# A change to a kernel

A Trainium2 kernel in raw Bass. Each change is traced through the code before it is run; then its result is given, and at the end why.

## The inputs

From the reference program:

~~~python
kernel_name = 'mk_decoder_postln_d2_seqx_r4_0d7c41'
~~~

The reference program's inputs, by name, type and shape:

~~~text
x: float32 [4, 512, 256]
ctx_1024: float32 [4, 1601, 256]
mask_BxS2_bk0: bool [4, 1601]
L0_attn_Wqkv: float32 [256, 768]
L0_attn_bqkv: float32 [768]
L0_attn_Wout: float32 [256, 256]
L0_attn_bout: float32 [256]
L0_attn_omega: float32 [2, 16, 16, 32]
L0_attn_quad_nodes: float32 [2]
L0_attn_quad_weights: float32 [2]
L0_xattn_W: float32 [256, 512]
L0_xattn_b: float32 [256]
L0_ffn_Wr: float32 [256, 8]
L0_ffn_br: float32 [8]
L0_ffn_ln_g: float32 [256]
L0_ffn_ln_b: float32 [256]
L0_ffn_W1: float32 [8, 256, 1024]
L0_ffn_b1: float32 [8, 1024]
L0_ffn_W2: float32 [8, 1024, 256]
L0_ffn_b2: float32 [8, 256]
L1_attn_in_proj_weight: float32 [3072, 256]
L1_attn_in_proj_bias: float32 [3072]
L1_attn_out_proj_weight: float32 [256, 1024]
L1_attn_out_proj_bias: float32 [256]
L1_xattn_kv_gate: float32 []
L1_xattn_gamma_media: float32 [256]
L1_xattn_beta_media: float32 [256]
L1_xattn_gamma_lat: float32 [256]
L1_xattn_beta_lat: float32 [256]
L1_xattn_Wq: float32 [256, 512]
L1_xattn_Wk: float32 [256, 512]
L1_xattn_Wv: float32 [256, 512]
L1_xattn_Wout: float32 [512, 256]
L1_ffn_gate_w: float32 [256, 8]
L1_ffn_w1: float32 [8, 256, 1024]
L1_ffn_b1: float32 [8, 1024]
L1_ffn_w2: float32 [8, 1024, 256]
L1_ffn_b2: float32 [8, 256]
~~~

## The kernel

This version passes the check below. Parts that the changes do not touch are left out, as marked.

~~~python
from contextlib import ExitStack
import numpy as np
import concourse.bass as bass
from concourse import mybir
F32 = mybir.dt.float32
F32R = mybir.dt.float32r
I32 = mybir.dt.int32
U32 = mybir.dt.uint32
U8 = mybir.dt.uint8
ALU = mybir.AluOpType
ACT = mybir.ActivationFunctionType
AX_X = mybir.AxisListType.X
P = 128
B, S, D = 4, 512, 256
KD = D // P
J = S // P
T = B * J
# ... lines 18 to 22 left out
E, F = 8, 1024
KF = F // P
def each(eng, go, pace, it):
    eng.wait_ge(go, it)
    eng.sem_inc(pace, 1)
def ends(eng, ended):
    eng.drain().then_inc(ended, 1)
def turn(sp, ended, go, pace, it, sems):
    sp.wait_ge(ended, it * 4)
    sp.sem_inc(pace, 1)
# ... lines 33 to 37 left out
    sp.sem_inc(go, 1)
def layer0_attention(nc, sc, g):
    ctx = ExitStack()
    with ctx:
        def sb(name, shape, dt=F32):
            return ctx.enter_context(nc.sbuf_tensor(name, shape, dt))
        loop_sems = []
        def sem(name, kept=False):
            s = ctx.enter_context(nc.semaphore(name))
            if not kept:
                loop_sems.append(s)
            return s
        PS = g["PS"]
        ident, X, LG = g["ident"], g["X"], g["LG"]
# ... lines 52 to 64 left out
        xT = sb("xT", [P, KD, S])
# ... lines 66 to 98 left out
        w_loaded = sem("a_w_loaded", True)
# ... lines 100 to 106 left out
        pace = sem("a_pace", True)
# ... lines 108 to 156 left out
        def _(sp):
            sp.dma_start(wqkv[:], g["L0_attn_Wqkv"]).then_inc(wqkv_loaded, 16)
            sp.dma_start(xT[:], g["xT"][0]).then_inc(xT_loaded, 16)
            sp.dma_start(bqkv[:], g["L0_attn_bqkv"]).then_inc(wqkv_loaded, 16)
            sp.dma_start(ctxT[:], g["ctxT"][0]).then_inc(ctx_loaded, 16)
            for dst, src in ((omega, g["L0_attn_omega"]),
# ... lines 163 to 165 left out
                sp.dma_start(dst[:], src).then_inc(w_loaded, 16)
            sp.dma_start(X[:], g["x"]).then_inc(x_loaded, 16)
            sp.sem_inc(go, 1)
            with sp.Fori(1, B + 1) as it:
                each(sp, go, pace, it)
                sp.wait_ge(cbc_ready, 1)
                sp.dma_start(ctxT[:], g["ctxT"][bass.ds(it, 1)].rearrange("o p k s -> p (o k) s"))\
                    .then_inc(ctx_loaded, 16)
                sp.wait_ge(qkv_done, J)
                sp.dma_start(xT[:], g["xT"][bass.ds(it, 1)].rearrange("o p k s -> p (o k) s"))\
                    .then_inc(xT_loaded, 16)
                turn(sp, ended, go, pace, it, loop_sems)
# ... lines 178 to 181 left out
        def _(pool):
# ... lines 183 to 193 left out
            pool.wait_ge(w_loaded, 16 * 9)
# ... lines 195 to 200 left out
            with pool.Fori(1, B + 1) as it:
                each(pool, go, pace, it)
                n[0] = 0
                nc.gpsimd.tensor_tensor(xres[:], X[:, bass.ds(it * J - J, J), :],
                                        bout[:, None, :].to_broadcast([P, J, D]), ALU.add).then_inc(xres_ready, 1)
                for s in range(J + 1):
                    if s < J:
                        pool.wait_ge(mv1_ready, s + 1)
                        link(nc.gpsimd.tensor_scalar(ve[:, 0:1], mv[:, 0, 1:2], LN_EPS, None, ALU.add))
                        nc.gpsimd.tensor_tensor(rs[:, 0:1], ve[:, 0:1], g["mhalf"][:], ALU.pow).then_inc(rs1_ready, 1)
                    if s >= 1:
                        pool.wait_ge(mv2_ready, s)
                        link(nc.gpsimd.tensor_scalar(ve[:, 1:2], mv[:, 1, 1:2], LN_EPS, None, ALU.add))
# ... lines 214 to 216 left out
        def _(act):
            act.wait_ge(consts, 8)
            with act.Fori(1, B + 1) as it:
                each(act, go, pace, it)
                for j in range(J + 3):
# ... lines 222 to 229 left out
                    if j >= 3:
                        at = j - 3
                        act.wait_ge(qkT_done, at + 1)
                        nc.scalar.copy(qkT[:, :, at * P:(at + 1) * P],
                                       PS[:, 4 + at % 2, :].rearrange("p (c n) -> p c n", c=4)).then_inc(qkT_ready, 1)
                for f in range(2 * PAIRS0):
# ... lines 236 to 239 left out
                    nc.scalar.activation(fe[:, f % 4, :], PS[:, f % 4, :], ACT.Exp, bias=fscale[:, 1:2],
                                         scale=fscale[:, 0:1]).then_inc(feat_exp, 1)
                for p in range(PAIRS0):
                    act.wait_ge(kfR_done, p + 1)
                    nc.scalar.copy(kfR[:, :, p, :],
                                   PS[:, 4 + p % 2, 0:(J - 1) * P].rearrange("p (j n) -> p j n", n=P))\
                        .then_inc(kfR_ready, 1)
                def turned(dst, bank, done, used, ready, s):
                    act.wait_ge(done, s + 1)
                    if s >= 1:
                        act.wait_ge(used, s)
                    nc.scalar.copy(dst[:], PS[:, bank, 0:D].rearrange("p (k n) -> p k n", k=KD)).then_inc(ready, 1)
                for s in range(J + 2):
                    if 0 <= s - 1 < J:
                        turned(oT, 4, oT_done, proj_done, oT_ready, s - 1)
                    if 0 <= s - 2 < J:
                        turned(x2T, 2, x2T_done, lg_done, x2T_ready, s - 2)
                    if 0 <= s - 1 < J:
                        turned(x1T, 5, x1T_done, part_done, x1T_ready, s - 1)
                act.wait_ge(x2_ready, J)
                nc.scalar.copy(X[:, bass.ds(it * J - J, J), :], x2[:])
                act.wait_ge(lg_ready, J)
                nc.scalar.copy(LG[:, bass.ds(it * J - J, J), :], lgs[:])
                ends(act, ended)
        @block.vector
        def _(dve):
# ... lines 266 to 272 left out
            with dve.Fori(1, B + 1) as it:
                each(dve, go, pace, it)
                n[0] = 0
                dve.wait_ge(ctx_loaded, 16 * it)
                dve.sem_inc(pace, 1)
# ... lines 278 to 282 left out
                def add_bias(j):
                    dve.wait_ge(qkv_done, j + 1)
                    u = PS[:, 2 * (j % 2):2 * (j % 2) + 2, :].rearrange("p b n -> p (b n)")
                    nc.vector.tensor_tensor(qk[:, j, :], u[:, 0:2 * D], bqkv[:, 0:2 * D], ALU.add).then_inc(qk_ready, 1)
                    nc.vector.tensor_tensor(v1[:, j, :, 0:HD0],
                                            u[:, 2 * D:3 * D].rearrange("p (h d) -> p h d", d=HD0),
                                            bqkv[:, 2 * D:3 * D].rearrange("p (h d) -> p h d", d=HD0),
                                            ALU.add).then_inc(v_ready, 1)
# ... lines 291 to 309 left out
                nc.vector.tensor_tensor(pb[:], PS[:, 7, 0:D], bx[:], ALU.add).then_inc(pb_ready, 1)
# ... lines 311 to 330 left out
                def add_state(s):
# ... lines 332 to 336 left out
                    else:
                        dve.wait_ge(state_ready, s)
                        ins = nc.vector.tensor_tensor(state[:], new, state[:], ALU.add)
# ... lines 340 to 349 left out
                def residual(s, i, done, add, r, ready, mv_ready):
# ... lines 351 to 353 left out
                    nc.vector.tensor_tensor(r[:], PS[:, 3, D * i:D * i + D], add, ALU.add).then_inc(ready, 1)
# ... lines 355 to 361 left out
                for s in range(J + 2):
# ... lines 363 to 377 left out
                    if 0 <= s - 1 < J:
                        norm(s - 1, 0, rs1_ready, r1, x1[:, s - 1, :], x1_ready)
                        dve.wait_ge(x1_ready, s)
                        nc.vector.tensor_tensor(x1pb[:], x1[:, s - 1, :], pb[:], ALU.add).then_inc(x1pb_ready, 1)
# ... lines 382 to 385 left out
                    if 0 <= s - 2 < J:
                        dve.wait_ge(lg_done, s - 1)
                        nc.vector.tensor_tensor(lgs[:, s - 2, :], PS[:, 2, D:D + E], brt[:], ALU.add)\
# ... lines 389 to 391 left out
        def _(pe):
            pe.wait_ge(wqkv_loaded, 32)
            pe.wait_ge(g["consts"], g["n_consts"])
            with pe.Fori(1, B + 1) as it:
                each(pe, go, pace, it)
                pe.wait_ge(xT_loaded, 16 * it)
                pe.sem_inc(pace, 1)
                def qkv(j):
                    if j >= 2:
                        pe.wait_ge(v_ready, j - 1)
                    for half, cols in ((0, 2 * D), (1, D)):
                        for k in range(KD):
                            mm = nc.tensor.matmul(PS[:, 2 * (j % 2) + half, 0:cols], xT[:, k, j * P:(j + 1) * P],
# ... lines 405 to 407 left out
                def turn_qk(j):
# ... lines 409 to 411 left out
                    for c in range(4):
                        mm = nc.tensor.transpose(PS[:, 4 + j % 2, c * P:(c + 1) * P], qk[:, j, c * P:(c + 1) * P],
                                                 ident[:])
# ... lines 415 to 417 left out
                pe.wait_ge(w_loaded, 16 * 9)
# ... lines 419 to 433 left out
                for p in range(PAIRS0):
# ... lines 435 to 437 left out
                    for j in range(J - 1):
                        mm = nc.tensor.transpose(PS[:, 4 + p % 2, j * P:(j + 1) * P], kfT[:, p, j * P:(j + 1) * P], ident[:])
# ... lines 440 to 476 left out
                def turn_rows(s, src, bank, ready, used, done):
# ... lines 478 to 482 left out
                    for k in range(KD):
                        mm = nc.tensor.transpose(PS[:, bank, k * P:(k + 1) * P], src[:, k * P:(k + 1) * P], ident[:])
# ... lines 485 to 520 left out
                        weigh(s, 3)
                    if s < J - 1:
                        new_state(s)
                    if second:
                        pe.wait_ge(x2T_ready, s - 1)
                        for k in range(KD):
                            mm = nc.tensor.matmul(PS[:, 2, D:D + E], x2T[:, k, :], wr[:, k, :],
                                                  start=(k == 0), stop=(k == KD - 1))
                        mm.then_inc(lg_done, 1)
                ends(pe, ended)
def tiles_of(choices):
    return choices * T + E - 1
def experts(nc, top, g, layer):
    C = layer + 1
    TC = T * C
    NT = tiles_of(C)
    xs, ys = g["xs%d" % layer], g["ys%d" % layer]
    PS, X, LG, ident, ones = g["PS"], g["X"], g["LG"], g["ident"], g["ones"]
    ctx = ExitStack()
    with ctx:
        def sb(name, shape, dt=F32):
# ... lines 542 to 548 stand in the diff
        slot = sb("slot", [P, TC], I32)
        tile_expert = sb("tile_expert", [P, NT + 2], I32)
        gates = sb("gates", [P, T, C])
# ... lines 552 to 564 stand in the diff
    NT = tiles_of(C)
    xs = g["xs%d" % layer]
    PS, X, LG, ones = g["PS"], g["X"], g["LG"], g["ones"]
    ctx = ExitStack()
    with ctx:
        def sb(name, shape, dt=F32):
            return ctx.enter_context(nc.sbuf_tensor("d%d_%s" % (layer, name), shape, dt))
        def sem(name):
            return ctx.enter_context(nc.semaphore("d%d_%s" % (layer, name)))
        before = sb("before", [P, P])
        iota = sb("iota", [P, NT + 2], I32)
        iotaf = sb("iotaf", [P, NT + 2])
        less = sb("less", [P, E])
        again = sb("again", [P, E, TC])
        lg2 = sb("lg2", [P, T, E])
        top = sb("top", [P, C, T])
        eq = sb("eq", [P, T, E])
        cand = sb("cand", [P, T, E])
        low = sb("low", [P, T])
        oh = sb("oh", [P, T, C, E])
        ex = sb("ex", [P, T, E])
# ... lines 586 to 595 left out
        past = sb("past", [P, NT + 2, E])
        tef = sb("tef", [P, NT + 2])
# ... lines 598 to 609 left out
        rows = xn if layer == 0 else X
        block = ctx.enter_context(nc.Block())
        @block.sync
        def _(sp):
# ... lines 614 to 616 left out
            sp.dma_start(b1[:], g["L%d_ffn_b1" % layer]).then_inc(b_loaded, 16)
            sp.dma_start(b2[:], g["L%d_ffn_b2" % layer]).then_inc(b_loaded, 16)
        @block.gpsimd
        def _(pool):
# ... lines 621 to 624 left out
            nc.gpsimd.iota(iota[:], [[1, NT + 2]], base=0, channel_multiplier=0).then_inc(consts, 1)
# ... lines 626 to 631 left out
            if layer == 0:
                pool.wait_ge(stats_ready, T)
                nc.gpsimd.tensor_scalar(rs[:], mv[:, :, 1], LN_EPS, None, ALU.add).then_inc(rs_ready, 1)
# ... lines 635 to 638 left out
            for t in range(T):
                if layer == 0:
                    pool.wait_ge(xn_ready, t + 1)
                for c in range(C):
                    n = t * C + c
                    pool.indirect_dma_start(out=xs[:, :], out_offset=bass.IndirectOffsetOnAxis(ap=slot[:, n:n + 1].bitcast(U32), axis=0),
                                            in_=rows[:, t, :], in_offset=None).then_inc(scattered, 16)
# ... lines 646 to 654 left out
        def _(dve):
# ... lines 656 to 661 left out
            link(nc.vector.tensor_scalar(less[:], iotaf[:, 0:E], -100.0, None, ALU.add))
            for c in range(C):
                src = LG if c == 0 else lg2
                link(nc.vector.reduce_max(top[:, c, :], src[:], AX_X))
                link(nc.vector.tensor_tensor(eq[:], src[:], top[:, c, :, None].to_broadcast([P, T, E]), ALU.is_equal))
                link(nc.vector.tensor_scalar(cand[:], eq[:], -100.0, None, ALU.mult))
                link(nc.vector.tensor_tensor(cand[:], cand[:], iotaf[:, None, 0:E].to_broadcast([P, T, E]), ALU.add))
# ... lines 669 to 671 left out
                if c < C - 1:
                    link(ins)
                    link(nc.vector.tensor_scalar(lg2[:], oh[:, :, c, :], -1e30, None, ALU.mult))
                    link(nc.vector.tensor_tensor(lg2[:], lg2[:], LG[:], ALU.add))
# ... lines 676 to 689 left out
            if C == 1:
                link(nc.vector.reduce_sum(gd[:], ex[:], AX_X))
                link(nc.vector.reciprocal(gates[:, :, 0], gd[:]))
            else:
                link(nc.vector.tensor_scalar(low[:], gd[:], 1.0, None, ALU.add))
                link(nc.vector.reciprocal(gates[:, :, 0], low[:]))
                link(nc.vector.tensor_tensor(gates[:, :, 1], gates[:, :, 0], gd[:], ALU.mult))
# ... lines 697 to 700 left out
            link(nc.vector.tensor_tensor_scan(flat(cum), flat(again), flat(tot), 0.0, ALU.mult, ALU.add))
# ... lines 702 to 705 left out
            link(nc.vector.tensor_tensor_scan(tend[:], ones[:, 0:E], ntile[:], 0.0, ALU.mult, ALU.add))
# ... lines 707 to 709 left out
            link(nc.vector.tensor_tensor(base[:], base[:], row0[:, :, None].to_broadcast([P, E, TC]), ALU.add))
            link(nc.vector.tensor_tensor(at[:], PS[:, 0, 0:TC * E].rearrange("p (n e) -> p n e", e=E),
                                         base[:].rearrange("p e n -> p n e"), ALU.add))
            link(nc.vector.tensor_tensor(at[:], at[:], oh[:].rearrange("p t c e -> p (t c) e"), ALU.mult))
            link(nc.vector.reduce_sum(slotf[:], at[:], AX_X))
            nc.vector.tensor_copy(slot[:], slotf[:]).then_inc(slot_ready, 1)
            if layer == 0:
                dve.wait_ge(rs_ready, 2)
                dve.wait_ge(ln_loaded, 32)
                for t in range(T):
                    link(nc.vector.tensor_scalar(xn[:, t, :], X[:, t, :], mv[:, t, 0:1], rs[:, t:t + 1],
                                                 ALU.subtract, ALU.mult))
                    link(nc.vector.tensor_tensor(xn[:, t, :], xn[:, t, :], lng[:], ALU.mult))
                    nc.vector.tensor_tensor(xn[:, t, :], xn[:, t, :], lnb[:], ALU.add).then_inc(xn_ready, 1)
            link(nc.vector.tensor_tensor(past[:], iotaf[:, :, None].to_broadcast([P, NT + 2, E]),
                                         tend[:, None, :].to_broadcast([P, NT + 2, E]), ALU.is_ge))
            link(nc.vector.reduce_sum(tef[:], past[:], AX_X))
            link(nc.vector.tensor_scalar(tef[:], tef[:], float(E - 1), None, ALU.min))
            link(nc.vector.tensor_copy(tile_expert[:], tef[:]))
        @block.tensor
        def _(pe):
            pe.wait_ge(oh_ready, 1)
            pe.wait_ge(consts, 2)
            flat = oh[:].rearrange("p t c e -> p (t c e)")
            nc.tensor.matmul(PS[:, 0, 0:TC * E], before[:], flat, start=True, stop=True)
            nc.tensor.matmul(PS[:, 1, 0:TC * E], ones[:], flat, start=True, stop=True).then_inc(counted, 1)
def multiply(nc, g, layer, w1, w2, b1, b2, tile_expert, load_expert, w_loaded, b_loaded):
    C = layer + 1
# ... lines 738 to 866 stand in the diff
    GROUP = 4
    LAG = 3 - C
    ctx = ExitStack()
    with ctx:
        def sb(name, shape, dt=F32):
            return ctx.enter_context(nc.sbuf_tensor("c%d_%s" % (layer, name), shape, dt))
        def sem(name):
            return ctx.enter_context(nc.semaphore("c%d_%s" % (layer, name)))
        yg = room[:, 0:T * C * D].rearrange("p (t c d) -> p t c d", t=T, c=C)
        bn, mv, ve, rs = sb("bn", [P, T, 6]), sb("mv", [P, T, 2]), sb("ve", [P, T]), sb("rs", [P, T])
        gathered = [sem("gathered%d" % i) for i in range(T // GROUP)]
        chain, stats_ready, rs_ready = sem("chain"), sem("stats_ready"), sem("rs_ready")
        ve_ready = sem("ve_ready")
        x_ready, stored = sem("x_ready"), sem("stored")
        block = ctx.enter_context(nc.Block())
        @block.sync
        def _(sp):
            if layer == 1:
                for q in range(T // GROUP):
                    sp.wait_ge(x_ready, q + 1)
                    at = slice(q * GROUP, (q + 1) * GROUP)
# ... lines 888 to 890 left out
        def _(pool):
            for q in range(T // GROUP + LAG):
                if q < T // GROUP:
                    for n in range(q * GROUP * C, (q + 1) * GROUP * C):
                        pool.indirect_dma_start(out=yg[:, n // C, n % C, :], out_offset=None, in_=ys[:, :],
                                                in_offset=bass.IndirectOffsetOnAxis(ap=slot[:, n:n + 1].bitcast(U32), axis=0))\
                            .then_inc(gathered[q], 16)
                if q >= LAG:
                    at = slice((q - LAG) * GROUP, (q - LAG + 1) * GROUP)
                    pool.wait_ge(stats_ready, q - LAG + 1)
                    nc.gpsimd.tensor_scalar(ve[:, at], mv[:, at, 1], LN_EPS, None, ALU.add).then_inc(ve_ready, 1)
# ... lines 902 to 905 left out
        def _(dve):
# ... lines 907 to 911 left out
            for q in range(T // GROUP + LAG):
                if q < T // GROUP:
                    dve.wait_ge(gathered[q], 16 * GROUP * C)
                    tiles = range(q * GROUP, (q + 1) * GROUP)
                    for c in range(C):
                        for t in tiles:
                            ins = nc.vector.scalar_tensor_tensor(X[:, t, :], yg[:, t, c, :], gates[:, t, c:c + 1],
                                                                 X[:, t, :], ALU.mult, ALU.add)
# ... lines 920 to 938 left out
def layer1_weights(nc, ctx, g):
    w = g["l1_w"] = ctx.enter_context(nc.sbuf_tensor("l1_w", [P, KD, 3 * P1], F32))
    wo = g["l1_wo"] = ctx.enter_context(nc.sbuf_tensor("l1_wo", [P, KF, D], F32))
    loaded = g["l1_loaded"] = ctx.enter_context(nc.semaphore("l1_w_loaded"))
    bias = g["l1_bias"] = ctx.enter_context(nc.sbuf_tensor("l1_bias", [3, NB1], BF16))
    ones3 = g["l1_ones3"] = ctx.enter_context(nc.sbuf_tensor("l1_ones3", [3, P], BF16))
    b_loaded = ctx.enter_context(nc.semaphore("l1_b_loaded"))
    sent = g["l1_bias_sent"] = ctx.enter_context(nc.semaphore("l1_bias_sent"))
    def prepare(pool, chain):
# ... lines 948 to 959 left out
        for i, part in enumerate((first, second, first)):
# ... lines 961 to 963 left out
            pool.dma_start(bias[i:i + 1, :], part).then_inc(sent, 16)
# ... lines 965 to 971 left out
        for k in range(0, KF, 4):
            pool.dma_start(wo[:, k:k + 4, :], g["L1_attn_wo"][:, k:k + 4, :]).then_inc(loaded, 16)
        g["l1_loads"] = 3 * KD + KF // 4
    g["l1_prepare"] = prepare
def layer1_attention(nc, top, g):
    ctx = ExitStack()
    with ctx:
        def sb(name, shape, dt=F32):
            return ctx.enter_context(nc.sbuf_tensor("l1_" + name, shape, dt))
        def sem(name):
            return ctx.enter_context(nc.semaphore("l1_" + name))
        PS, X, ident = g["PS"], g["X"], g["ident"]
        w, wo, w_loaded = g["l1_w"], g["l1_wo"], g["l1_loaded"]
        RING, PB, OB = 4, 4, 6
        bias, ones3, bias_sent = g["l1_bias"], g["l1_ones3"], g["l1_bias_sent"]
        xT = sb("xT", [P, B, KD, P])
# ... lines 988 to 993 left out
        oT = sb("oT", [P, 2, KF, P])
# ... lines 995 to 1018 left out
        def rstd(pool, grp):
            pool.wait_ge(mv_ready, (grp + 1) * B)
            nc.gpsimd.tensor_scalar(ve[:], mv[:, :, 1], LN_EPS, None, ALU.add).then_inc(rs_ready, 1)
# ... lines 1022 to 1054 left out
        def _(act):
            def move(grp, u):
                n = grp * USES + u
                act.wait_ge(ring_done, n + 1)
                if u < TURNED:
                    dst = xT[:, 2 * u:2 * u + 2].rearrange("p s k n -> p (s k n)")
# ... lines 1061 to 1065 left out
                nc.scalar.copy(dst, PS[:, n % RING, :]).then_inc(ring_free, 1)
            for u in range(USES):
                move(0, u)
            for grp in range(J):
# ... lines 1070 to 1075 left out
                for s in range(B):
# ... lines 1077 to 1080 left out
                    nc.scalar.copy(oT[:, s % 2].rearrange("p c n -> p (c n)"),
                                   PS[:, OB:OB + 2, :].rearrange("p b n -> p (b n)")).then_inc(oT_ready, 1)
        @block.vector
        def _(dve):
# ... lines 1085 to 1091 left out
            def residual(grp, s):
                if s == 0:
                    dve.wait_ge(proj_done, (grp + 1) * B)
                nc.vector.tensor_tensor(r[:, s, :], PS[:, PB + s // 2, (s % 2) * D:(s % 2 + 1) * D], tile(s, grp), ALU.add)\
# ... lines 1096 to 1115 left out
            for grp in range(J):
# ... lines 1117 to 1143 left out
                for s in range(B):
# ... lines 1145 to 1149 left out
                    link(nc.vector.tensor_tensor(o[:, s, :], o[:, s, :], prod[:, 0, :], ALU.add))
                    dve.wait_ge(pp_ready, at + 1)
                    nc.vector.tensor_tensor(o[:, s, :], o[:, s, :], pp[:, 0, :], ALU.add).then_inc(third_added, 1)
                    dve.wait_ge(third_added, grp * B + s + 1)
                    dve.wait_ge(pp_ready, at + 2)
                    nc.vector.tensor_tensor(o[:, s, :], o[:, s, :], pp[:, 1, :], ALU.add).then_inc(o_ready, 1)
# ... lines 1156 to 1160 left out
        def _(pe):
            def fill(grp, u):
# ... lines 1163 to 1166 left out
                if u < TURNED:
                    for i in range(2):
                        for k in range(KD):
                            mm = nc.tensor.transpose(bank[:, (i * KD + k) * P:(i * KD + k + 1) * P],
                                                     tile(2 * u + i, grp)[:, k * P:(k + 1) * P], ident[:])
                else:
# ... lines 1173 to 1176 left out
                    nc.tensor.matmul(bank, ones3[:], bias[:, at], start=True, stop=False)
                    for k in range(KD):
                        mm = nc.tensor.matmul(bank, xT[:, s, k, :], w[:, k, at], start=False, stop=(k == KD - 1))
                mm.then_inc(ring_done, 1)
            def turn_out(grp, s):
# ... lines 1182 to 1185 left out
                for c in range(KF):
                    mm = nc.tensor.transpose(PS[:, OB + c // 4, (c % 4) * P:(c % 4 + 1) * P],
                                             o[:, s, c * P:(c + 1) * P], ident[:])
                mm.then_inc(oT_done, 1)
            def project(grp, s):
# ... lines 1191 to 1194 left out
                nc.tensor.matmul(out, ones3[:], bias[:, 3 * P1:NB1], start=True, stop=False)
                for c in range(KF):
                    mm = nc.tensor.matmul(out, oT[:, s % 2, c, :], wo[:, c, :], start=False, stop=(c == KF - 1))
                mm.then_inc(proj_done, 1)
            pe.wait_ge(w_loaded, 16 * g["l1_loads"])
# ... lines 1200 to 1213 left out
def layer1_cross(nc, top, g):
# ... lines 1215 to 1228 left out
    RING, TB, AVB = 4, 4, 6
    ctx = ExitStack()
    with ctx:
        def sb(name, shape, dt=F32):
            return ctx.enter_context(nc.sbuf_tensor("x_" + name, shape, dt))
        loop_sems = []
        def sem(name, kept=False):
            s = ctx.enter_context(nc.semaphore("x_" + name))
            if not kept:
                loop_sems.append(s)
            return s
        PS, X, LG, ident = g["PS"], g["X"], g["LG"], g["ident"]
# ... lines 1241 to 1276 left out
        w_loaded, ended, go, pace = sem("w_loaded", True), sem("ended", True), sem("go", True), sem("pace", True)
# ... lines 1278 to 1319 left out
        USE = {use: n for n, use in enumerate(use for u, g in STEPS for use in ring_uses(u, g))}
# ... lines 1321 to 1337 left out
        def _(sp):
# ... lines 1339 to 1343 left out
            for dst, src in ((wv, "L1_xattn_Wv"), (wo, "L1_xattn_Wout"),
                             (wg, "L1_ffn_gate"), (cols, "L1_xattn_cols")):
                sp.dma_start(dst[:], g[src]).then_inc(w_loaded, 16)
            sp.sem_inc(go, 1)
            with sp.Fori(1, B + 1) as it:
                each(sp, go, pace, it)
                sp.dma_start(mask8, g["mask"][bass.ds(it - 1, 1), :].to_broadcast([P, S2])).then_inc(mask_loaded, 16)
# ... lines 1351 to 1361 left out
                load_context(bass.ds(it, 1))
                turn(sp, ended, go, pace, it, loop_sems)
            sp.wait_ge(cx_loaded, 32 * (B + 1))
        @block.gpsimd
        def _(pool):
# ... lines 1367 to 1370 left out
            def context_rstd(n):
                pool.wait_ge(cx_stats, n)
                pool.sem_inc(pace, 1)
                nc.gpsimd.tensor_scalar(ve[:, J:NS], mv[:, J:NS, 1], LN_EPS, None, ALU.add).then_inc(cx_eps, 1)
                pool.wait_ge(cx_eps, n)
                pool.sem_inc(pace, 1)
# ... lines 1377 to 1379 left out
            with pool.Fori(1, B + 1) as it:
                each(pool, go, pace, it)
                pool.wait_ge(stats_ready, 1)
                nc.gpsimd.tensor_scalar(ve[:, 0:J], mv[:, 0:J, 1], LN_EPS, None, ALU.add).then_inc(rs_ready, 1)
# ... lines 1384 to 1386 left out
                for j in range(J):
                    pool.wait_ge(mv_ready, j + 1)
                    nc.gpsimd.tensor_scalar(ve[:, j:j + 1], mv[:, j, 1:2], LN_EPS, None, ALU.add).then_inc(rs5_ready, 1)
# ... lines 1390 to 1393 left out
        def _(act):
            act.wait_ge(w_loaded, 16 * 4)
            with act.Fori(1, B + 1) as it:
                each(act, go, pace, it)
                for i, (kind, t0, nt) in enumerate(GROUPS):
                    for k in range(KD):
# ... lines 1400 to 1406 left out
                        nc.scalar.activation(dst, PS[:, n % 4, 0:wd], ACT.Identity, bias=cols[:, at + KD + k:at + KD + k + 1],
                                             scale=cols[:, at + k:at + k + 1]).then_inc(nT_ready, 1)
                def high(use):
                    kind, a, c = use
                    act.wait_ge(ring_done, USE[use] + 1)
                    src = PS[:, USE[use] % RING, :]
                    if kind == "q":
                        ins = nc.scalar.mul(qs[:, a % 2, 0, :], src, HDX ** -0.5)
                    elif kind == "k":
                        to, of = even(c)
                        for i in range(2):
                            own = slice(i * HDX, (i + 1) * HDX)
                            ins = nc.scalar.copy(ks[own, a % 2, i, to], src[own, of])
                    elif kind == "b":
                        if a >= 1:
                            act.wait_ge(ring_free, USE["b", a - 1, 0] + 1)
                        ins = nc.scalar.copy(rb[:], src[:, 0:QU * P])
                    else:
                        np_, at, nt = values_of(c)
                        ins = nc.scalar.copy(
                            vs[0:np_, at, :, 0, :],
                            src[0:np_, 0:nt * VG * HDX].rearrange("p (t h d) -> p t h d", t=nt, h=VG))
                    ins.then_inc(ring_act, 1)
                def probs(r, half):
# ... lines 1431 to 1434 left out
                    ins = nc.scalar.activation(sm[:, r % NSM, of], sm[:, r % NSM, of], ACT.Exp, bias=nm[:, r % 2:r % 2 + 1],
# ... lines 1436 to 1438 left out
                for u, g in STEPS:
                    if 0 <= u < UNITS:
# ... lines 1441 to 1444 left out
                        nc.scalar.copy(ps[0:np_, 0, 2 * g:2 * g + nt, :],
                                       PS[0:np_, TB + (u * GT + g) % 2, 0:nt * QU * P]
# ... lines 1447 to 1453 left out
                for j in range(J):
# ... lines 1455 to 1457 left out
                    nc.scalar.copy(x5T[:, j % 2].rearrange("p c n -> p (c n)"), PS[:, 4 + j % 2, 0:D]).then_inc(x5T_ready, 1)
                ends(act, ended)
        @block.vector
        def _(dve):
# ... lines 1462 to 1468 left out
            def context_stats(n):
                dve.wait_ge(cx_loaded, n * 32)
                dve.sem_inc(pace, 1)
# ... lines 1472 to 1475 left out
                dve.sem_inc(pace, 1)
# ... lines 1477 to 1479 left out
            def context_norm(n):
                dve.wait_ge(cx_rs, n)
                dve.sem_inc(pace, 1)
# ... lines 1483 to 1487 left out
            with dve.Fori(1, B + 1) as it:
                each(dve, go, pace, it)
                n[0] = 0
                link(nc.vector.tensor_copy(lx, X[:, bass.ds(it * J - J, J), :]))
# ... lines 1492 to 1507 left out
                def read(use):
                    kind, a, c = use
                    src = PS[:, USE[use] % RING, :]
# ... lines 1511 to 1513 left out
                    if kind == "s":
# ... lines 1515 to 1519 left out
                        ins = nc.vector.tensor_tensor_reduce(
                            out=sm[:, r % NSM, lo:hi], in0=src[:, 0:hi - lo], in1=maskf[:, lo:hi], scale=1.0,
                            scalar=-3e38, op0=ALU.add, op1=ALU.max, accum_out=mx[:, r % 2, c:c + 1])
                    elif kind == "q":
                        ins = nc.vector.scalar_tensor_tensor(qs[:, a % 2, 1, :], src, HDX ** -0.5,
                                                             qs[:, a % 2, 0, :].bitcast(F32), ALU.mult, ALU.subtract)
                    elif kind == "k":
                        to, of = even(c)
                        for i in range(2):
                            own, other = slice(i * HDX, (i + 1) * HDX), slice((1 - i) * HDX, (2 - i) * HDX)
                            ins = nc.vector.tensor_tensor(ks[other, a % 2, i, to], src[own, of],
                                                          ks[own, a % 2, i, to].bitcast(F32), ALU.subtract)
                    elif kind == "v":
                        np_, at, nt = values_of(c)
                        ins = nc.vector.tensor_tensor(
                            vs[0:np_, at, :, 1, :],
                            src[0:np_, 0:nt * VG * HDX].rearrange("p (t h d) -> p t h d", t=nt, h=VG),
# ... lines 1537 to 1550 left out
                for u, g in STEPS:
                    if 0 <= u < UNITS:
                        np_, nt = pair(g)
                        dve.wait_ge(ph_ready, u * GT + g + 1)
                        nc.vector.tensor_tensor(ps[0:np_, 1, 2 * g:2 * g + nt, :],
                                                PS[0:np_, TB + (u * GT + g) % 2, 0:nt * QU * P]
# ... lines 1557 to 1559 left out
                        if g == 0:
                            at = (u * QU) % (2 * NSM)
                            dve.wait_ge(p_ready, (u + 1) * QU)
                            link(nc.vector.tensor_tensor(rrec[:, at:at + QU], rsum[:, 0, at:at + QU], rsum[:, 1, at:at + QU], ALU.add))
# ... lines 1564 to 1570 left out
                nc.vector.tensor_copy(lx, X[:, bass.ds(it * J - J, J), :]).then_inc(lx_again, 1)
                dve.wait_ge(lx_again, 1)
                context_stats(it + 1)
                for j in range(J):
# ... lines 1575 to 1577 left out
                    link(nc.vector.tensor_tensor(lx[:, j, :], PS[:, 2 + j % 2, 0:D], lx[:, j, :], ALU.add))
# ... lines 1579 to 1591 left out
        def _(pe):
            pe.wait_ge(w_loaded, 16 * 4)
            if KE > KEYS:
                pe.wait_ge(kv_padded, 1)
            with pe.Fori(1, B + 1) as it:
                each(pe, go, pace, it)
                pe.wait_ge(cx_ready, it)
                pe.sem_inc(pace, 1)
                for i, (kind, t0, nt) in enumerate(GROUPS):
                    if kind == "lat":
                        pe.wait_ge(ln_ready, J)
                    for k in range(KD):
# ... lines 1604 to 1606 left out
                        for t in range(nt):
                            if kind == "lat":
                                src, np_ = ln[:, t, k * P:(k + 1) * P], P
                            else:
                                np_ = P if t0 + t < CT - 1 else LAST
                                src = cx[0:np_, t0 + t, k * P:(k + 1) * P]
# ... lines 1613 to 1709 left out
def expert_inputs(a, layer, names):
    w1, b1, w2, b2 = (a["L%d_ffn_%s" % (layer, n)] for n in names)
# ... lines 1712 to 1744 left out
def constants(nc, ctx, g):
    sb = lambda name, shape, dt=F32: ctx.enter_context(nc.sbuf_tensor(name, shape, dt))
    g["PS"] = ctx.enter_context(nc.psum_tensor("PS", [P, 8, 512], F32))
    g["X"] = sb("X", [P, T, D])
    g["LG"] = sb("LG", [P, T, E])
    g["ident"] = sb("ident", [P, P])
# ... lines 1751 to 1757 left out
    def clear(eng, layer):
        n = tiles_of(layer + 1) + 2
        eng.wait_ge(g["consts"], g["n_consts"])
# ... lines 1761 to 1763 left out
    for layer in range(2):
        n = tiles_of(layer + 1)
        g["xs%d" % layer] = nc.dram_tensor("xs%d" % layer, ((n + 2) * P, D), F32, kind="Internal").ap()
        g["ys%d" % layer] = nc.dram_tensor("ys%d" % layer, (n * P, D), F32, kind="Internal").ap()
    with nc.Block() as block:
        @block.gpsimd
        def _(pool):
            pool.memset(g["ident"][:], 0.0).then_inc(g["consts"], 1)
# ... lines 1772 to 1795 left out
def kernel(**inputs):
# ... lines 1797 to 1801 left out
    xT = np.zeros((B + 1, P, KD, S), x.dtype)
# ... lines 1803 to 1811 left out
    ins = {
        "x": x.reshape(B, J, P, D).transpose(2, 0, 1, 3).reshape(P, T, D),
        "xT": xT,
        "ctxT": one_more(c.reshape(B, s2, KD, P).transpose(0, 3, 2, 1)),
        "L0_attn_Wqkv": rows_of(a["L0_attn_Wqkv"], KD),
        "L0_attn_bqkv": spread(a["L0_attn_bqkv"]),
# ... lines 1818 to 1838 left out
~~~

## The check

Each version is built for the chip and then run in the instruction-level simulator with its race detector on. The run must end, and the outputs must be finite and agree with the reference within bounds. A version can fail by a data race, a semaphore race, a deadlock, NaN or inf, wrong values, a read of memory that it has not written, or a refusal by the build. The simulator fills memory that was never written with NaN and refuses most reads of bytes that still belong to an earlier tile.

## Change 1, to the kernel above

~~~diff
--- before.py
+++ after.py
@@ -542,7 +542,7 @@
             return ctx.enter_context(nc.sbuf_tensor("f%d_%s" % (layer, name), shape, dt))
         def sem(name):
             return ctx.enter_context(nc.semaphore("f%d_%s" % (layer, name)))
-        w1 = sb("w1", [P, E * KD * F])
+        w1 = sb("w1", [P, W1_SLOTS, KD * F])
         w2 = sb("w2", [P, E * KF * D])
         b1 = sb("b1", [P, E * KF])
         b2 = sb("b2", [P, E * D])
@@ -552,13 +552,13 @@
         w_loaded, b_loaded = sem("w_loaded"), sem("b_loaded")
         def load_expert(eng, e):
             if e >= 1:
-                eng.wait_ge(w_loaded, 32 * e)
-            eng.dma_start(w1[:, e * KD * F:(e + 1) * KD * F], g["L%d_ffn_w1" % layer][e]).then_inc(w_loaded, 16)
+                eng.wait_ge(w_loaded, 16 * e)
             eng.dma_start(w2[:, e * KF * D:(e + 1) * KF * D], g["L%d_ffn_w2" % layer][e]).then_inc(w_loaded, 16)
         dispatch(nc, g, layer, slot, tile_expert, gates, load_expert, b1, b2, b_loaded)
         multiply(nc, g, layer, w1, w2, b1, b2, tile_expert, load_expert, w_loaded, b_loaded)
-        collect(nc, g, layer, slot, gates, w1)
+        collect(nc, g, layer, slot, gates, w2)
 EARLY = 1
+W1_SLOTS = 3
 def dispatch(nc, g, layer, slot, tile_expert, gates, load_expert, b1, b2, b_loaded):
     C = layer + 1
     TC = T * C
@@ -738,129 +738,143 @@
     NT = tiles_of(C)
     xs, ys = g["xs%d" % layer], g["ys%d" % layer]
     PS, ident = g["PS"], g["ident"]
-    XB, HB, TB, YB = 0, 1, 3, 5
+    XB, HB, YB = 0, 2, 6
+    SLOTS = W1_SLOTS
     ctx = ExitStack()
     with ctx:
         def sb(name, shape, dt=F32):
             return ctx.enter_context(nc.sbuf_tensor("m%d_%s" % (layer, name), shape, dt))
         def sem(name):
             return ctx.enter_context(nc.semaphore("m%d_%s" % (layer, name)))
-        xin = sb("xin", [P, D])
-        xT = sb("xT", [P, KD, P])
-        hrow = sb("hrow", [P, F])
-        hT = sb("hT", [P, KF, P])
-        y = sb("y", [P, D])
-        xin_loaded, xT_done, xT_ready = sem("xin_loaded"), sem("xT_done"), sem("xT_ready")
-        h_done, hrow_ready, hT_done, hT_ready = sem("h_done"), sem("hrow_ready"), sem("hT_done"), sem("hT_ready")
-        y_done, y_ready, y_free = sem("y_done"), sem("y_ready"), sem("y_free")
+        xin = sb("xin", [P, 2, D])
+        xT = sb("xT", [P, 2, KD, P])
+        hT = sb("hT", [P, 2, KF, P])
+        y = sb("y", [P, 2, D])
+        xin_loaded = [sem("xin%d_loaded" % i) for i in range(2)]
+        w1_loaded = [sem("w1%d_loaded" % i) for i in range(SLOTS)]
+        y_stored = [sem("y%d_stored" % i) for i in range(2)]
+        xT_done, xT_ready = sem("xT_done"), sem("xT_ready")
+        h_done, hT_ready = sem("h_done"), sem("hT_ready")
+        y_done, y_ready = sem("y_done"), sem("y_ready")
         pace, prepared = sem("pace"), sem("prepared")
         block = ctx.enter_context(nc.Block())
-        rows = lambda a, i: a[bass.ds(i * P, P), :]
+        rows = lambda a, i: a[i * P:(i + 1) * P, :]
+        def expert_of(eng, i):
+            return eng.value_load(tile_expert[0:1, i:i + 1], min_val=0, max_val=E - 1)
         @block.sync
         def _(sp):
-            sp.dma_start(xin[:], xs[0:P, :]).then_inc(xin_loaded, 16)
-            sp.wait_ge(xT_done, 1)
-            sp.dma_start(xin[:], xs[P:2 * P, :]).then_inc(xin_loaded, 16)
-            sp.sem_inc(y_free, 16)
-            with sp.Fori(1, NT + 1) as it:
-                sp.wait_ge(xT_done, it + 1)
-                sp.dma_start(xin[:], rows(xs, it + 1)).then_inc(xin_loaded, 16)
-                sp.wait_ge(y_ready, it)
-                sp.dma_start(rows(ys, it - 1), y[:]).then_inc(y_free, 16)
-            sp.wait_ge(y_free, 16 * (NT + 1))
-            sp.wait_ge(xin_loaded, 16 * (NT + 2))
+            def load_x(i):
+                if i >= 2:
+                    sp.wait_ge(xT_done, i - 1)
+                sp.dma_start(xin[:, i % 2, :], rows(xs, i)).then_inc(xin_loaded[i % 2], 16)
+            def load_w1(i):
+                if i >= SLOTS:
+                    sp.wait_ge(h_done, i - SLOTS + 1)
+                e = expert_of(sp, i)
+                sp.dma_start(w1[:, i % SLOTS, :], g["L%d_ffn_w1" % layer][bass.ds(e, 1)].rearrange("o p n -> p (o n)"))\
+                    .then_inc(w1_loaded[i % SLOTS], 16)
+            load_x(0)
+            load_w1(0)
+            load_x(1)
+            for i in range(1, SLOTS):
+                load_w1(i)
+            for i in range(NT):
+                if i + 2 < NT:
+                    load_x(i + 2)
+                if i + SLOTS < NT:
+                    load_w1(i + SLOTS)
+                sp.wait_ge(y_ready, i + 1)
+                sp.dma_start(rows(ys, i), y[:, i % 2, :]).then_inc(y_stored[i % 2], 16)
+            for q in range(2):
+                sp.wait_ge(y_stored[q], 16 * ((NT + 1 - q) // 2))
         @block.gpsimd
         def _(pool):
             for e in range(EARLY, E):
                 load_expert(pool, e)
-            pool.wait_ge(w_loaded, 32 * E)
+            pool.wait_ge(w_loaded, 16 * E)
             if layer == 0:
                 g["l1_prepare"](pool, prepared)
         @block.tensor
         def _(pe):
-            def turn_tile():
+            def turn_tile(i):
+                pe.wait_ge(xin_loaded[i % 2], 16 * (i // 2 + 1))
+                if i >= 2:
+                    pe.wait_ge(xT_ready, i - 1)
                 for k in range(KD):
-                    mm = nc.tensor.transpose(PS[:, XB, k * P:(k + 1) * P], xin[:, k * P:(k + 1) * P], ident[:])
+                    mm = nc.tensor.transpose(PS[:, XB + i % 2, k * P:(k + 1) * P], xin[:, i % 2, k * P:(k + 1) * P], ident[:])
                 mm.then_inc(xT_done, 1)
-            def hidden(e):
-                pe.wait_ge(w_loaded, e * 32 + 32)
-                pe.sem_inc(pace, 1)
-                for n in range(F // 512):
+            def hidden(i):
+                pe.wait_ge(w1_loaded[i % SLOTS], 16 * (i // SLOTS + 1))
+                pe.wait_ge(xT_ready, i + 1)
+                if i >= 2:
+                    pe.wait_ge(hT_ready, i - 1)
+                for c in range(KF):
                     for k in range(KD):
-                        mm = nc.tensor.matmul(PS[:, HB + n, :], xT[:, k, :],
-                                              w1[:, bass.ds(e * (KD * F) + (k * F + n * 512), 512)],
+                        mm = nc.tensor.matmul(PS[:, HB + 2 * (i % 2) + c // 4, (c % 4) * P:(c % 4 + 1) * P],
+                                              w1[:, i % SLOTS, k * F + c * P:k * F + (c + 1) * P], xT[:, i % 2, k, :],
                                               start=(k == 0), stop=(k == KD - 1))
                 mm.then_inc(h_done, 1)
-            pe.wait_ge(xin_loaded, 16)
-            turn_tile()
-            pe.wait_ge(xT_ready, 1)
-            hidden(pe.value_load(tile_expert[0:1, 0:1], min_val=0, max_val=E - 1))
-            pe.wait_ge(xin_loaded, 32)
-            turn_tile()
-            with pe.Fori(1, NT + 1) as it:
-                e = pe.value_load(tile_expert[0:1, bass.ds(it - 1, 1)], min_val=0, max_val=E - 1)
-                e1 = pe.value_load(tile_expert[0:1, bass.ds(it, 1)], min_val=0, max_val=E - 1)
-                pe.wait_ge(hrow_ready, it)
+            def output(i):
+                e = expert_of(pe, i)
+                pe.wait_ge(w_loaded, e * 16 + 16)
                 pe.sem_inc(pace, 1)
+                pe.wait_ge(hT_ready, i + 1)
+                if i >= 2:
+                    pe.wait_ge(y_ready, i - 1)
                 for c in range(KF):
-                    mm = nc.tensor.transpose(PS[:, TB + c // 4, (c % 4) * P:(c % 4 + 1) * P],
-                                             hrow[:, c * P:(c + 1) * P], ident[:])
-                mm.then_inc(hT_done, 1)
-                pe.wait_ge(xT_ready, it + 1)
-                pe.sem_inc(pace, 1)
-                hidden(e1)
-                pe.wait_ge(xin_loaded, it * 16 + 32)
-                pe.sem_inc(pace, 1)
-                turn_tile()
-                pe.wait_ge(hT_ready, it)
-                pe.sem_inc(pace, 1)
-                for c in range(KF):
-                    mm = nc.tensor.matmul(PS[:, YB, 0:D], hT[:, c, :], w2[:, bass.ds(e * (KF * D) + c * D, D)],
+                    mm = nc.tensor.matmul(PS[:, YB + i % 2, 0:D], hT[:, i % 2, c, :], w2[:, bass.ds(e * (KF * D) + c * D, D)],
                                           start=(c == 0), stop=(c == KF - 1))
                 mm.then_inc(y_done, 1)
-        def activate(eng, it, e):
-            eng.wait_ge(hT_done, it)
-            eng.sem_inc(pace, 1)
+            turn_tile(0)
+            turn_tile(1)
+            for i in range(NT + 1):
+                if i < NT:
+                    hidden(i)
+                if i + 2 < NT:
+                    turn_tile(i + 2)
+                if i >= 1:
+                    output(i - 1)
+        def activate(eng, i):
+            e = expert_of(eng, i)
+            eng.wait_ge(h_done, i + 1)
+            if i >= 2:
+                eng.wait_ge(y_done, i - 1)
             for c in range(KF):
-                src = PS[:, TB + c // 4, (c % 4) * P:(c % 4 + 1) * P]
+                src = PS[:, HB + 2 * (i % 2) + c // 4, (c % 4) * P:(c % 4 + 1) * P]
                 bias = b1[:, bass.ds(e * KF + c, 1)]
                 if layer == 0:
-                    ins = nc.vector.tensor_scalar(hT[:, c, :], src, bias, 0.0, ALU.add, ALU.max)
+                    ins = nc.vector.tensor_scalar(hT[:, i % 2, c, :], src, bias, 0.0, ALU.add, ALU.max)
                 else:
-                    ins = nc.scalar.activation(hT[:, c, :], src, ACT.Gelu, bias=bias)
+                    ins = nc.scalar.activation(hT[:, i % 2, c, :], src, ACT.Gelu, bias=bias)
             ins.then_inc(hT_ready, 1)
         @block.scalar
         def _(act):
-            turned = PS[:, XB, 0:D].rearrange("p (k n) -> p k n", k=KD)
-            hidden_rows = PS[:, HB:HB + 2, :].rearrange("p b n -> p (b n)")
+            def turned(i):
+                act.wait_ge(xT_done, i + 1)
+                if i >= 2:
+                    act.wait_ge(h_done, i - 1)
+                nc.scalar.copy(xT[:, i % 2], PS[:, XB + i % 2, 0:D].rearrange("p (k n) -> p k n", k=KD)).then_inc(xT_ready, 1)
             act.wait_ge(b_loaded, 32)
-            act.wait_ge(xT_done, 1)
-            nc.scalar.copy(xT[:], turned).then_inc(xT_ready, 1)
-            act.wait_ge(h_done, 1)
-            nc.scalar.copy(hrow[:], hidden_rows).then_inc(hrow_ready, 1)
-            act.wait_ge(xT_done, 2)
-            nc.scalar.copy(xT[:], turned).then_inc(xT_ready, 1)
-            with act.Fori(1, NT + 1) as it:
+            turned(0)
+            turned(1)
+            for i in range(NT):
+                if i + 2 < NT:
+                    turned(i + 2)
                 if layer == 1:
-                    activate(act, it, act.value_load(tile_expert[0:1, bass.ds(it - 1, 1)], min_val=0, max_val=E - 1))
-                act.wait_ge(h_done, it + 1)
-                act.sem_inc(pace, 1)
-                nc.scalar.copy(hrow[:], hidden_rows).then_inc(hrow_ready, 1)
-                act.wait_ge(xT_done, it + 2)
-                act.sem_inc(pace, 1)
-                nc.scalar.copy(xT[:], turned).then_inc(xT_ready, 1)
+                    activate(act, i)
         @block.vector
         def _(dve):
             dve.wait_ge(b_loaded, 32)
-            with dve.Fori(1, NT + 1) as it:
-                e = dve.value_load(tile_expert[0:1, bass.ds(it - 1, 1)], min_val=0, max_val=E - 1)
-                if layer == 0:
-                    activate(dve, it, e)
-                dve.wait_ge(y_free, it * 16)
-                dve.sem_inc(pace, 1)
-                dve.wait_ge(y_done, it)
-                dve.sem_inc(pace, 1)
-                nc.vector.tensor_tensor(y[:], PS[:, YB, 0:D], b2[:, bass.ds(e * D, D)], ALU.add).then_inc(y_ready, 1)
+            for i in range(NT + 1):
+                if i >= 1:
+                    e = expert_of(dve, i - 1)
+                    dve.wait_ge(y_done, i)
+                    if i >= 3:
+                        dve.wait_ge(y_stored[(i - 1) % 2], 16 * ((i - 1) // 2))
+                    nc.vector.tensor_tensor(y[:, (i - 1) % 2, :], PS[:, YB + (i - 1) % 2, 0:D], b2[:, bass.ds(e * D, D)], ALU.add)\
+                        .then_inc(y_ready, 1)
+                if layer == 0 and i < NT:
+                    activate(dve, i)
 def collect(nc, g, layer, slot, gates, room):
     C = layer + 1
     ys, X = g["ys%d" % layer], g["X"]
~~~

### Trace

1. Hunks in order.
 - experts: `w1` goes from [P, 16384] to [P, 3, 2048] floats.
 - `load_expert` now loads only `w2`, and its step on `w_loaded` goes from 32 to 16. `collect` takes `w2` as `room`. `W1_SLOTS = 3` is new.
 - multiply: banks become XB 0-1, HB 2-5, YB 6-7. `hrow` and the TB banks go. `xin`, `xT`, `hT`, `y` get two slots.
 - New semaphores: `xin_loaded[2]`, `w1_loaded[3]`, `y_stored[2]`. Removed: `hrow_ready`, `hT_done`, `y_free`.
 - The sync block is unrolled and fetches `w1` per tile through `expert_of`. The gpsimd block's final wait is 16 * E.
 - The tensor block has `turn_tile`, `hidden` (now giving transposed hidden values directly) and `output`. The scalar and vector blocks are unrolled.

2. Constants. E=8, F=1024, KD=2, KF=8, D=256, T=16. `tiles_of` gives 23 for layer 0 and 39 for layer 1. Space per partition: `w1` drops from 64 KiB to 24 KiB. `xin`, `xT` and `y` grow 1 KiB each, `hT` grows 4 KiB and `hrow` frees 4 KiB. The net is a decrease.

3. `w_loaded`. Expert e waits for `16 * e` before it is issued, so only one `w2` transfer is in flight on the semaphore. The last value is 128, and `pool.wait_ge(w_loaded, 16 * E)` asks 128. PE's `e * 16 + 16` asks at most 128. The line that issues expert 0 is left out; the pool block starts at `EARLY = 1`. Counts agree.

4. Is `w2` big enough and idle as `room`? `collect` slices T*C*D, at most 8192 of 16384 floats. Its gathers start in a later Block, after the multiply block that reads `w2`. Size is fine.

5. Operands of `hidden`. lhsT is `w1[:, i % SLOTS, k * F + c * P : ...]`, [128, 128]. rhs is `xT[:, i % 2, k, :]`, [128, 128]. The output is 128 columns in bank HB + 2*(i%2) + c//4. For i=0 that is banks 2-3, for i=1 banks 4-5. The result is F-chunk by token, which is what the old transpose of `hrow` produced, so `b1` at `e * KF + c` remains a per-partition bias. Four groups share a bank, each with its own start. The Trainium skill's PSUM page says a starting matmul clears the bits of the whole bank but not data. Each group ends (k=1) before the next begins, so nothing is lost.

6. `w1` slot reuse. Load 3 waits `h_done >= 1`, which is `hidden(0)`, the last reader of slot 0. Load 22 waits 20, which is `hidden(19)`, and 19 % 3 = 22 % 3 = 1. `hidden(3)` waits `w1_loaded[0] >= 32`. Slot and count match.

7. Other slots. `turn_tile(2)` overwrites bank 0 after `xT_ready >= 1`. `turned(2)` overwrites `xT` slot 0 after `h_done >= 1`. `hidden(2)` overwrites banks 2-3 after `hT_ready >= 1`. `activate(2)` overwrites `hT` slot 0 after `y_done >= 1`. `output(2)` overwrites bank 6 after `y_ready >= 1`. DVE at i=3 writes `y` slot 0 after `y_stored[0] >= 16`, the store of tile 0. The two-slot data guards hold.

8. Final stores: with NT=23, q=0 asks 16*12 for tiles 0, 2, ..., 22, and q=1 asks 16*11. Both match what is issued.

9. Do the queues make progress together? SP in order, layer 0:
 - `load_x(0)`, `load_w1(0)`, `load_x(1)`, `load_w1(1)`, `load_w1(2)`: no waits.
 - loop i=0: `load_x(2)` waits `xT_done >= 1`; `load_w1(3)` waits `h_done >= 1`; then `sp.wait_ge(y_ready, 1)`; store 0.
 - loop i=1: `load_x(3)` waits `xT_done >= 2`, and so on.
 So `load_x(3)` sits behind `y_ready >= 1` on SP.

10. PE in order:
 - `turn_tile(0)`, `turn_tile(1)`: `xin_loaded[0] >= 16`, `xin_loaded[1] >= 16`; both arrive. `xT_done` = 2.
 - i=0: `hidden(0)` needs `w1_loaded[0] >= 16` and `xT_ready >= 1`; `h_done` = 1. `turn_tile(2)` needs `xin_loaded[0] >= 32`, from `load_x(2)`, which SP issues before its y wait. `xT_done` = 3.
 - i=1: `hidden(1)` needs `w1_loaded[1] >= 16`, `xT_ready >= 2`; `h_done` = 2. `turn_tile(3)` needs `xin_loaded[1] >= 16 * (3 // 2 + 1)` = 32. Only then comes `output(0)`.

11. Who can bring `xin_loaded[1]` to 32? Its increments are `load_x(1)`, `load_x(3)`, `load_x(5)`, and so on. Before `load_x(3)` it stands at 16, and SP issues `load_x(3)` only past `sp.wait_ge(y_ready, 1)`.

12. Who can bring `y_ready` to 1? Only DVE's `tensor_tensor` at i=1, behind `dve.wait_ge(y_done, 1)`. `y_done` rises only in `output`, and `output(0)` stands after `turn_tile(3)` on PE. The Trainium skill's tensor engine page lets weight loads move ahead in PE's queue but keeps matmuls in program order, so `output(0)` cannot pass the blocked transpose. Cycle: PE waits for SP's fourth x load, SP waits for `y_ready`, DVE waits for `y_done`, and `y_done` needs PE.

13. Could another engine break it? ACT does `turned(0)`, `turned(1)`, `turned(2)` and then waits `xT_done >= 4` for `turned(3)`. DVE has finished `activate(0)` and waits for `y_done`. Pool loads `w2` only. None increments `xin_loaded[1]` or `y_done`. The removed preamble, with two x loads before the loop and load `it + 1` ahead of the y wait, served an order in which only the next tile's turn preceded the output. The new PE order turns two tiles beyond the current hidden, hence three beyond the output.

14. Weighing. Data guards, shapes and banks came out consistent, and no earlier fault appears in the printed dispatch changes. The new `value_load` on SP rests on builder behaviour that is not visible. The cycle of steps 9 to 12 does not depend on timing and is met in layer 0's multiply, with nothing stored to `ys0`. The forecast is a stop with PE at `turn_tile(3)`, SP at `y_ready >= 1` and DVE at `y_done >= 1`.

Verdict before the run: it deadlocks (chance of passing: 2 in 100).

### Result

The version deadlocked.

~~~text
DeadlockException: Deadlock detected!
simulate(): machine quiescent with 5 timeline(s) still parked — deadlock:
  Core 0: SP waits for DVE, DVE waits for PE, PE waits for SP.
  The program has branches, so an instruction said to be still to come may never run.
  Core 0: SP is stuck at I-1455 (DMACopy, kernel.py:787): m0_y_ready (Sem189) is 0 and must be >= 1. DVE I-4225 (TensorTensor, kernel.py:874) would add 1, but comes 1 instruction after I-21518, where DVE is stuck; 22 more instructions would add to it.
  Core 0: DVE is stuck at I-21518 (FusedRegOps, just before kernel.py:874): m0_y_done (Sem188) is 0 and must be >= 1. PE I-1995 (Matmult, kernel.py:825) would add 1, but comes 23 instructions after I-1921, where PE is stuck; 22 more instructions would add to it.
  Core 0: PE is stuck at I-1921 (EventSemaphore, just before kernel.py:804): m0_xin1_loaded (Sem178) is 16 and must be >= 32. SP I-1457 (DMACopy, kernel.py:769) would add 16, but comes 1 instruction after I-1455, where SP is stuck; 9 more instructions would add to it.
  Core 0: PL is stuck at I-6114 (EventSemaphore, just after kernel.py:987): barrier_Pool_Activation_PE_DVE_SP_gather (Sem96) is 0 and must be >= 4. SP I-6111 (Drain, just after kernel.py:787) would add 1, but comes 140 instructions after I-1455, where SP is stuck; 27 more instructions would add to it.
  ... the rest is left out
~~~

## Trying a fix

Steps 9 to 12 found it: m0_xin1_loaded stays at 16 of 32 because `load_x(3)` is queued on SP behind m0_y_ready >= 1, DVE lacks m0_y_done, and PE cannot reach `output(0)`. The repair must issue x three tiles ahead of the store, matching PE's unchanged order.

~~~diff
--- before.py
+++ after.py
@@ -779,7 +779,8 @@
             for i in range(1, SLOTS):
                 load_w1(i)
+            load_x(2)
             for i in range(NT):
-                if i + 2 < NT:
-                    load_x(i + 2)
+                if i + 3 < NT:
+                    load_x(i + 3)
                 if i + SLOTS < NT:
                     load_w1(i + SLOTS)
~~~

Before the wait for `y_ready` of i + 1, SP has now issued x up to i + 3, the last tile that PE turns before `output(i)`. `load_x(i + 3)` waits only for `turn_tile(i + 1)`, so two slots still suffice and one load per semaphore is in flight. The loads remain 0 to NT - 1. The remaining risk is a fault in collect or layer 1 that the stop hid; the other printed guards trace cleanly. Chance of passing: 88 in 100.

The patched version passed the check.

The run confirms that the ring was the fault and that no second one hid behind it in the check; the patched version was not run on a chip. The patch cures the stop and keeps three `w1` slots and two-slot buffers. SP now waits for `turn_tile(i + 1)` before store i, a wait that the full pipeline had already implied. With SP's order left as change 1 had it, PE could instead run `output(i - 1)` before `turn_tile(i + 2)`, with less turned ahead; that repair was not run.

## Why change 1 failed

The rule comes from the code and the message: an in-order queue may not place an increment behind a wait that needs that increment's consumer to move on. Before the change, pass `it` of SP issued load `it + 1` ahead of its `y_ready` wait, and PE turned that same tile before the output of tile `it - 1`, so the two orders matched.

A chip would be expected to hang too (not run): the Trainium skill's hang page names unsatisfiable semaphore waits as a cause, and its tensor engine page lets only weight loads move ahead, never matmuls.

The trace in hindsight. Steps 9 to 12 decided it, and they hold.

Step 13 has two false phrases off the ring. "Pool loads `w2` only": in layer 0 it also runs `g["l1_prepare"](pool, prepared)`, whose DMAs fill `w`, `bias` and `wo` of layer 1; none of this raises `xin_loaded[1]` or `y_done`. "only the next tile's turn preceded the output": at it=1 the old PE waited `it * 16 + 32` = 48 and turned tile 2 before the output of tile 0, two tiles beyond it; the new order turns three beyond.

Step 3 left expert 0's unprinted load open; the patched version passes, so its count works. The builder's `value_load` on SP, doubted in step 14, was also accepted.

To carry over. When a loop is unrolled into a deeper software pipeline, compare how many tiles each engine runs ahead: the loading queue must issue every load that the consumer uses before output i ahead of its own wait for output i, here the load for tile i + 3.
